# Top MLP on split float32r matmuls: hi/lo halves of W_top1 (second block), W_top2, h1 and a1 placed in retired layer buffers

A Trainium2 kernel in raw Bass, reviewed for correctness before it was run.

## The reference

~~~python
import numpy as np
import jax
import jax.numpy as jnp
def _softmax(x, axis=-1):
    return jax.nn.softmax(x, axis=axis)
def _gelu(x):
    return jax.nn.gelu(x, approximate=True)
def _silu(x):
    return jax.nn.silu(x)
def _sigmoid(x):
    return jax.nn.sigmoid(x)
def _layernorm(x, axis=-1, eps=1e-05):
    m = jnp.mean(x, axis=axis, keepdims=True)
    v = jnp.var(x, axis=axis, keepdims=True)
    return (x - m) / jnp.sqrt(v + eps)
def _scatter_add(tgt, idx, src, axis=0):
    return tgt.at[idx].add(src)
def _segment_sum(src, seg, n):
    return jax.ops.segment_sum(src, seg, n)
kernel_name = 'mk_dlrm_tower_d1_rec_r8_890407'
def setup_inputs(seed: int=0):
    np.random.seed(seed)
    _w = jnp.asarray
    def _rec_inputs():
        import jax
        import jax.numpy as jnp
        _tk = jax.random.key(seed)
        dense_ctx = jax.random.normal(jax.random.fold_in(_tk, 190), (512, 16), jnp.float32)
        ids = jnp.stack([jax.random.randint(jax.random.fold_in(_tk, 200 + f), (512,), 0, v, jnp.int32) for f, v in enumerate([1250, 125000, 125000, 125000, 12500, 12500, 1250, 1250, 125000, 12500, 12500, 125000, 12500, 1000, 125000, 1000, 12500, 125000, 1000, 12500, 1000, 1000, 1000, 1000, 1250, 1000, 1250, 1000, 1000, 1000, 1250, 1250])], axis=1)
        tbl_0 = 0.05 * jax.random.normal(jax.random.fold_in(_tk, 500 + 0), (1250, 32), jnp.float32)
        tbl_1 = 0.05 * jax.random.normal(jax.random.fold_in(_tk, 500 + 1), (125000, 32), jnp.float32)
        tbl_2 = 0.05 * jax.random.normal(jax.random.fold_in(_tk, 500 + 2), (125000, 32), jnp.float32)
        tbl_3 = 0.05 * jax.random.normal(jax.random.fold_in(_tk, 500 + 3), (125000, 32), jnp.float32)
        tbl_4 = 0.05 * jax.random.normal(jax.random.fold_in(_tk, 500 + 4), (12500, 32), jnp.float32)
        tbl_5 = 0.05 * jax.random.normal(jax.random.fold_in(_tk, 500 + 5), (12500, 32), jnp.float32)
        tbl_6 = 0.05 * jax.random.normal(jax.random.fold_in(_tk, 500 + 6), (1250, 32), jnp.float32)
        tbl_7 = 0.05 * jax.random.normal(jax.random.fold_in(_tk, 500 + 7), (1250, 32), jnp.float32)
        tbl_8 = 0.05 * jax.random.normal(jax.random.fold_in(_tk, 500 + 8), (125000, 32), jnp.float32)
        tbl_9 = 0.05 * jax.random.normal(jax.random.fold_in(_tk, 500 + 9), (12500, 32), jnp.float32)
        tbl_10 = 0.05 * jax.random.normal(jax.random.fold_in(_tk, 500 + 10), (12500, 32), jnp.float32)
        tbl_11 = 0.05 * jax.random.normal(jax.random.fold_in(_tk, 500 + 11), (125000, 32), jnp.float32)
        tbl_12 = 0.05 * jax.random.normal(jax.random.fold_in(_tk, 500 + 12), (12500, 32), jnp.float32)
        tbl_13 = 0.05 * jax.random.normal(jax.random.fold_in(_tk, 500 + 13), (1000, 32), jnp.float32)
        tbl_14 = 0.05 * jax.random.normal(jax.random.fold_in(_tk, 500 + 14), (125000, 32), jnp.float32)
        tbl_15 = 0.05 * jax.random.normal(jax.random.fold_in(_tk, 500 + 15), (1000, 32), jnp.float32)
        tbl_16 = 0.05 * jax.random.normal(jax.random.fold_in(_tk, 500 + 16), (12500, 32), jnp.float32)
        tbl_17 = 0.05 * jax.random.normal(jax.random.fold_in(_tk, 500 + 17), (125000, 32), jnp.float32)
        tbl_18 = 0.05 * jax.random.normal(jax.random.fold_in(_tk, 500 + 18), (1000, 32), jnp.float32)
        tbl_19 = 0.05 * jax.random.normal(jax.random.fold_in(_tk, 500 + 19), (12500, 32), jnp.float32)
        tbl_20 = 0.05 * jax.random.normal(jax.random.fold_in(_tk, 500 + 20), (1000, 32), jnp.float32)
        tbl_21 = 0.05 * jax.random.normal(jax.random.fold_in(_tk, 500 + 21), (1000, 32), jnp.float32)
        tbl_22 = 0.05 * jax.random.normal(jax.random.fold_in(_tk, 500 + 22), (1000, 32), jnp.float32)
        tbl_23 = 0.05 * jax.random.normal(jax.random.fold_in(_tk, 500 + 23), (1000, 32), jnp.float32)
        tbl_24 = 0.05 * jax.random.normal(jax.random.fold_in(_tk, 500 + 24), (1250, 32), jnp.float32)
        tbl_25 = 0.05 * jax.random.normal(jax.random.fold_in(_tk, 500 + 25), (1000, 32), jnp.float32)
        tbl_26 = 0.05 * jax.random.normal(jax.random.fold_in(_tk, 500 + 26), (1250, 32), jnp.float32)
        tbl_27 = 0.05 * jax.random.normal(jax.random.fold_in(_tk, 500 + 27), (1000, 32), jnp.float32)
        tbl_28 = 0.05 * jax.random.normal(jax.random.fold_in(_tk, 500 + 28), (1000, 32), jnp.float32)
        tbl_29 = 0.05 * jax.random.normal(jax.random.fold_in(_tk, 500 + 29), (1000, 32), jnp.float32)
        tbl_30 = 0.05 * jax.random.normal(jax.random.fold_in(_tk, 500 + 30), (1250, 32), jnp.float32)
        tbl_31 = 0.05 * jax.random.normal(jax.random.fold_in(_tk, 500 + 31), (1250, 32), jnp.float32)
        _rk = jax.random.fold_in(_tk, 7)
        W_top1 = 0.0606339 * jax.random.normal(jax.random.fold_in(_tk, 801), (272, 512), jnp.float32)
        W_top2 = 0.0441942 * jax.random.normal(jax.random.fold_in(_tk, 802), (512, 256), jnp.float32)
        W_top3 = 0.0625 * jax.random.normal(jax.random.fold_in(_tk, 803), (256, 1), jnp.float32)
        b_top1 = jnp.zeros((512,), jnp.float32)
        b_top2 = jnp.zeros((256,), jnp.float32)
        return (dense_ctx, ids, tbl_0, tbl_1, tbl_2, tbl_3, tbl_4, tbl_5, tbl_6, tbl_7, tbl_8, tbl_9, tbl_10, tbl_11, tbl_12, tbl_13, tbl_14, tbl_15, tbl_16, tbl_17, tbl_18, tbl_19, tbl_20, tbl_21, tbl_22, tbl_23, tbl_24, tbl_25, tbl_26, tbl_27, tbl_28, tbl_29, tbl_30, tbl_31, W_top1, b_top1, W_top2, b_top2, W_top3)
    dense_ctx, ids, tbl_0, tbl_1, tbl_2, tbl_3, tbl_4, tbl_5, tbl_6, tbl_7, tbl_8, tbl_9, tbl_10, tbl_11, tbl_12, tbl_13, tbl_14, tbl_15, tbl_16, tbl_17, tbl_18, tbl_19, tbl_20, tbl_21, tbl_22, tbl_23, tbl_24, tbl_25, tbl_26, tbl_27, tbl_28, tbl_29, tbl_30, tbl_31, W_top1, b_top1, W_top2, b_top2, W_top3 = _rec_inputs()
    def _L0_rec_setup():
        import jax, jax.numpy as jnp
        import numpy as np
        B, F, D = (512, 32, 32)
        LAYER_SIZE = [128, 128]
        def _cin_forward(inputs, filters):
            x0 = inputs
            prev = inputs
            outs = []
            for W in filters:
                z = jnp.einsum('bhd,bmd->bhmd', x0, prev)
                b, h, m, d = z.shape
                z = z.reshape(b, h * m, d)
                cur = jnp.einsum('bpd,pn->bnd', z, W[0])
                cur = jax.nn.relu(cur)
                prev = cur
                outs.append(cur)
            result = jnp.concatenate(outs, axis=1)
            return jnp.sum(result, axis=-1)
        key = jax.random.key(seed)
        k1, k2, k3 = jax.random.split(key, 3)
        inputs = jax.random.normal(k1, (B, F, D), dtype=jnp.float32)
        field_nums = [F] + LAYER_SIZE
        filter_0 = jax.random.normal(k2, (1, field_nums[0] * field_nums[0], field_nums[1]), dtype=jnp.float32) * 0.05
        filter_1 = jax.random.normal(k3, (1, field_nums[0] * field_nums[1], field_nums[2]), dtype=jnp.float32) * 0.05
        return {'inputs': inputs, 'filter_0': filter_0, 'filter_1': filter_1}
    _L0_rec_all = _L0_rec_setup()
    _L0_rec_in = {k: v for k, v in _L0_rec_all.items() if k in ('filter_0', 'filter_1')}
    del _L0_rec_all
    return {'dense_ctx': dense_ctx, 'ids': ids, 'tbl_0': tbl_0, 'tbl_1': tbl_1, 'tbl_2': tbl_2, 'tbl_3': tbl_3, 'tbl_4': tbl_4, 'tbl_5': tbl_5, 'tbl_6': tbl_6, 'tbl_7': tbl_7, 'tbl_8': tbl_8, 'tbl_9': tbl_9, 'tbl_10': tbl_10, 'tbl_11': tbl_11, 'tbl_12': tbl_12, 'tbl_13': tbl_13, 'tbl_14': tbl_14, 'tbl_15': tbl_15, 'tbl_16': tbl_16, 'tbl_17': tbl_17, 'tbl_18': tbl_18, 'tbl_19': tbl_19, 'tbl_20': tbl_20, 'tbl_21': tbl_21, 'tbl_22': tbl_22, 'tbl_23': tbl_23, 'tbl_24': tbl_24, 'tbl_25': tbl_25, 'tbl_26': tbl_26, 'tbl_27': tbl_27, 'tbl_28': tbl_28, 'tbl_29': tbl_29, 'tbl_30': tbl_30, 'tbl_31': tbl_31, 'W_top1': W_top1, 'b_top1': b_top1, 'W_top2': W_top2, 'b_top2': b_top2, 'W_top3': W_top3, 'L0_rec_filter_0': _L0_rec_in['filter_0'], 'L0_rec_filter_1': _L0_rec_in['filter_1']}
def reference(dense_ctx, ids, tbl_0, tbl_1, tbl_2, tbl_3, tbl_4, tbl_5, tbl_6, tbl_7, tbl_8, tbl_9, tbl_10, tbl_11, tbl_12, tbl_13, tbl_14, tbl_15, tbl_16, tbl_17, tbl_18, tbl_19, tbl_20, tbl_21, tbl_22, tbl_23, tbl_24, tbl_25, tbl_26, tbl_27, tbl_28, tbl_29, tbl_30, tbl_31, W_top1, b_top1, W_top2, b_top2, W_top3, L0_rec_filter_0, L0_rec_filter_1):
    import jax
    import jax.numpy as jnp
    def _L0_rec_ref(inputs, filter_0, filter_1):
        import jax, jax.numpy as jnp
        import numpy as np
        B, F, D = (512, 32, 32)
        LAYER_SIZE = [128, 128]
        def _cin_forward(inputs, filters):
            x0 = inputs
            prev = inputs
            outs = []
            for W in filters:
                z = jnp.einsum('bhd,bmd->bhmd', x0, prev)
                b, h, m, d = z.shape
                z = z.reshape(b, h * m, d)
                cur = jnp.einsum('bpd,pn->bnd', z, W[0])
                cur = jax.nn.relu(cur)
                prev = cur
                outs.append(cur)
            result = jnp.concatenate(outs, axis=1)
            return jnp.sum(result, axis=-1)
        return _cin_forward(inputs, (filter_0, filter_1))
    e = jnp.stack([tbl_0[ids[:, 0]], tbl_1[ids[:, 1]], tbl_2[ids[:, 2]], tbl_3[ids[:, 3]], tbl_4[ids[:, 4]], tbl_5[ids[:, 5]], tbl_6[ids[:, 6]], tbl_7[ids[:, 7]], tbl_8[ids[:, 8]], tbl_9[ids[:, 9]], tbl_10[ids[:, 10]], tbl_11[ids[:, 11]], tbl_12[ids[:, 12]], tbl_13[ids[:, 13]], tbl_14[ids[:, 14]], tbl_15[ids[:, 15]], tbl_16[ids[:, 16]], tbl_17[ids[:, 17]], tbl_18[ids[:, 18]], tbl_19[ids[:, 19]], tbl_20[ids[:, 20]], tbl_21[ids[:, 21]], tbl_22[ids[:, 22]], tbl_23[ids[:, 23]], tbl_24[ids[:, 24]], tbl_25[ids[:, 25]], tbl_26[ids[:, 26]], tbl_27[ids[:, 27]], tbl_28[ids[:, 28]], tbl_29[ids[:, 29]], tbl_30[ids[:, 30]], tbl_31[ids[:, 31]]], axis=1)
    z = _L0_rec_ref(e, L0_rec_filter_0, L0_rec_filter_1)
    z = z.reshape(z.shape[0], -1)
    h = jnp.concatenate([z, dense_ctx], axis=1)
    h = jnp.maximum(h @ W_top1 + b_top1, 0.0)
    h = jnp.maximum(h @ W_top2 + b_top2, 0.0)
    y = h @ W_top3
    return y
_drawn_inputs = setup_inputs
def setup_inputs(seed=0):
    import zlib
    import numpy as np
    out = dict(_drawn_inputs(seed))
    spreads = {'b_top1': (0.0, 0.432), 'b_top2': (0.0, 0.423)}
    factors = {'tbl_0': 5.844,
     'tbl_1': 6.294,
     'tbl_2': 5.84,
     'tbl_3': 6.175,
     'tbl_4': 5.98,
     'tbl_5': 5.976,
     'tbl_6': 6.192,
     'tbl_7': 6.382,
     'tbl_8': 5.933,
     'tbl_9': 6.174,
     'tbl_10': 5.99,
     'tbl_11': 6.07,
     'tbl_12': 6.333,
     'tbl_13': 6.006,
     'tbl_14': 6.258,
     'tbl_15': 5.945,
     'tbl_16': 5.934,
     'tbl_17': 6.024,
     'tbl_18': 5.974,
     'tbl_19': 5.743,
     'tbl_20': 5.589,
     'tbl_21': 6.279,
     'tbl_22': 6.007,
     'tbl_23': 6.174,
     'tbl_24': 6.567,
     'tbl_25': 6.182,
     'tbl_26': 5.928,
     'tbl_27': 5.877,
     'tbl_28': 6.042,
     'tbl_29': 6.025,
     'tbl_30': 6.646,
     'tbl_31': 5.858,
     'L0_rec_filter_1': 8.0}
    for name, (base, spread) in spreads.items():
        noise = np.random.default_rng([zlib.crc32(name.encode()), seed]).standard_normal(out[name].shape)
        drawn = base * np.exp(spread * noise) if base else spread * noise
        out[name] = jnp.asarray(drawn.astype(out[name].dtype))
    for name, factor in factors.items():
        out[name] = (out[name] * factor).astype(out[name].dtype)
    return out
~~~

## The kernel before

This version passed the check below.

~~~python
from contextlib import ExitStack
import numpy as np
import concourse.bass as bass
from concourse import mybir
F32 = mybir.dt.float32
F32R = mybir.dt.float32r
I32 = mybir.dt.int32
U32 = mybir.dt.uint32
ALU = mybir.AluOpType
ACT = mybir.ActivationFunctionType
AX = mybir.AxisListType
B, F, D, N, DENSE = 512, 32, 32, 128, 16
TOP1, TOP2 = 512, 256
P = 128
BT = P // D
TILES = B // BT
TG = 4
GROUPS = TILES // TG
COLS = TG * P
KP = 5
SH = P // F
BANK = 512
HB = BANK // N
NK = F // HB
RING = 6
SLOTS = 3
BUFS = 3
LASTK = KP - 1
WARM_UP = 22
W1_LOADS = 4
ACT_BANKS = ((0, 1, 3, 5, 6),) * TG
DVE_BANKS = tuple(tuple(k for k in range(NK) if k not in a) for a in ACT_BANKS)
ADD = 12
ADDS_LAST = ((0, 8), (8, 12))
HALVES = 2
def signals(banks, g, u, k):
    if k < 0:
        g, u, k = (g, u - 1, k + NK) if u else (g.plus(-1), TG - 1, k + NK)
    return g.times(sum(map(len, banks)), sum(map(len, banks[:u])) + sum(x <= k for x in banks[u]))
class Group:
    def __init__(self, i, r):
        self.i, self.r = (i if 0 <= r < SLOTS else i + r // SLOTS), r % SLOTS
    def plus(self, n):
        return Group(self.i, self.r + n)
    def times(self, k, add=0):
        return self.i * (SLOTS * k) + (self.r * k + add)
    def uses(self, k):
        return self.i * k + k
def wait(engine, semaphore, value):
    if not isinstance(value, int) or value > 0:
        engine.wait_ge(semaphore, value)
def over_groups(engine, body):
    body(Group(0, 0), 0)
    body(Group(0, 1), 1)
    loops = (GROUPS - 2) // SLOTS - 1
    with engine.Fori(0, loops) as i:
        for r in range(2, 2 + SLOTS):
            body(Group(i, r), None)
    for g in range(2 + SLOTS * loops, GROUPS):
        body(Group(g // SLOTS, g % SLOTS), g)
LAST = Group((GROUPS - 1) // SLOTS, (GROUPS - 1) % SLOTS)
def tower(nc, ids, bounds, copy_of, table, dense_t, w0a, w0b, w1, wt1, bt1, wt2, bt2, wt3, y):
    ctx = ExitStack()
    with ctx:
        def sb(name, shape, dt=F32):
            return ctx.enter_context(nc.sbuf_tensor(name, shape, dt))
        def sem(name):
            return ctx.enter_context(nc.semaphore(name))
        et = nc.dram_tensor("et_scratch", [2 * F, B * D], F32, kind="Internal").ap()
        ids_sb = sb("ids_sb", [P, TILES], I32)
        idf = sb("idf", [P, TILES])
        neg = sb("neg", [P, TILES])
        bounds_sb = sb("bounds_sb", [P, 3])
        rows = sb("rows", [P, TILES], U32)
        rows_now = sb("rows_now", [P, SLOTS, TG], U32)
        gat = sb("gat", [P, SLOTS, TG * D])
        es = sb("es", [P, SLOTS, TG, F])
        first = sb("first", [P, COLS])
        second = sb("second", [P, KP, COLS])
        z = sb("z", [P, KP, COLS])
        z_hi = sb("z_hi", [P, KP, COLS], F32R)
        z_lo = sb("z_lo", [P, KP, COLS], F32R)
        copy_sb = sb("copy_sb", [P, 2])
        c = sb("c", [P, COLS])
        c_hi = sb("c_hi", [P, SLOTS, COLS], F32R)
        c_lo = sb("c_lo", [P, SLOTS, COLS], F32R)
        w0_sum = sb("w0_sum", [P, KP, N])
        w0_hi = sb("w0_hi", [P, KP, N], F32R)
        w0_lo = sb("w0_lo", [P, KP, N], F32R)
        w1_hi = sb("w1_hi", [P, F, N], F32R)
        w1_lo = sb("w1_lo", [P, F, N], F32R)
        prod = sb("prod", [P, BUFS, F, N])
        csum = sb("csum", [P, N])
        c1 = sb("c1", [P, 2, N])
        ones_b = sb("ones_b", [P, BT])
        h0 = sb("h0", [P, B])
        h1 = sb("h1", [P, B])
        hd = sb("hd", [DENSE, B])
        wt1_sb = sb("wt1_sb", [P, 2, TOP1])
        wt1_d = sb("wt1_d", [DENSE, TOP1])
        bt1_sb = sb("bt1_sb", [P, TOP1 // P])
        wt2_sb = sb("wt2_sb", [P, TOP1 // P, TOP2])
        bt2_sb = sb("bt2_sb", [P, TOP2 // P])
        wt3_sb = sb("wt3_sb", [P, TOP2 // P])
        y_sb = sb("y_sb", [1, B])
        w1_raw = prod[:, 0, :, :]
        w0a_sb = prod[:, 1, 0:KP, :]
        w0b_sb = prod[:, 1, KP:2 * KP, :]
        a1 = z[:, 0:4, :]
        a2 = second[:, 0:2, :]
        ps_y = ctx.enter_context(nc.psum_tensor("ps_y", [P, RING, BANK], F32))
        ps_c = ctx.enter_context(nc.psum_tensor("ps_c", [P, COLS], F32))
        ps_h1 = ctx.enter_context(nc.psum_tensor("ps_h1", [P, B], F32))
        ids_in = sem("ids_in")
        w0_in = sem("w0_in")
        w1_in = [sem(f"w1_in{n}") for n in range(W1_LOADS)]
        top_in = sem("top_in")
        rows_step = sem("rows_step")
        w_ready = sem("w_ready")
        w1_hi_ready = sem("w1_hi_ready")
        w0_step = sem("w0_step")
        ones_zeroed = sem("ones_zeroed")
        rows_staged = sem("rows_staged")
        pool_passed = sem("pool_passed")
        sp_passed = sem("sp_passed")
        gathered = [sem(f"gathered{s}") for s in range(SLOTS)]
        et_written = sem("et_written")
        pairs_in = [sem(f"pairs_in{k}") for k in range(KP)]
        es_ready = sem("es_ready")
        z_ready = sem("z_ready")
        z_hi_ready = sem("z_hi_ready")
        z_lo_ready = sem("z_lo_ready")
        first_odd_z_lo = sem("first_odd_z_lo")
        l0_done = sem("l0_done")
        c_ready = sem("c_ready")
        c_hi_ready = sem("c_hi_ready")
        c_lo_ready = sem("c_lo_ready")
        first_c_hi = sem("first_c_hi")
        first_c = sem("first_c")
        first_c_lo = sem("first_c_lo")
        h0_done = sem("h0_done")
        y_ready = sem("y_ready")
        act_scaled = sem("act_scaled")
        dve_scaled = sem("dve_scaled")
        added = sem("added")
        reduced = sem("reduced")
        c1_ready = sem("c1_ready")
        h1_done = sem("h1_done")
        h1_copied = sem("h1_copied")
        mm_top = sem("mm_top")
        act_top = sem("act_top")
        y_out = sem("y_out")
        block = ctx.enter_context(nc.Block())
        def buffer_of(g, u):
            return (TG * g.r + u) % BUFS
        def before(g, u, n=1):
            return (g, u - n) if u >= n else (g.plus(-1), u + TG - n)
        def bank_of(g, u, k):
            return (NK * (TG * g.r + u) + k) % RING
        free = [ps_y[:, bank_of(LAST, TG - 1, k), :] for k in range(NK - RING, NK)]
        ps_a1, ps_a2 = free[:TOP1 // P], free[TOP1 // P:]
        @block.sync
        def _(sp):
            sp.dma_start(ids_sb[:, :], ids).then_inc(ids_in, 16)
            sp.dma_start(bounds_sb[:, :], bounds).then_inc(ids_in, 16)
            sp.dma_start(w0a_sb, w0a).then_inc(w0_in, 16)
            sp.dma_start(w0b_sb, w0b).then_inc(w0_in, 16)
            sp.dma_start(copy_sb[:, :], copy_of).then_inc(w0_in, 16)
            for n in range(W1_LOADS):
                fields = slice(n * F // W1_LOADS, (n + 1) * F // W1_LOADS)
                sp.dma_start(w1_raw[:, fields, :], w1.rearrange("(h m) n -> m h n", m=N)[:, fields, :]).then_inc(w1_in[n], 16)
            def pairs(g):
                cols = g.times(COLS)
                sp.wait_ge(gathered[g.r], g.uses(16 * TG))
                sp.sem_inc(sp_passed, 1)
                for copy in range(2):
                    here = et[copy * F:(copy + 1) * F, bass.ds(cols, COLS)].rearrange("f (b c) -> b f c", b=BT)
                    sp.dma_start(here, gat[:, g.r, :]).then_inc(et_written, 16)
                sp.wait_ge(et_written, g.times(32, 32))
                sp.sem_inc(sp_passed, 1)
                wait(sp, z_ready, g.times(KP))
                sp.sem_inc(sp_passed, 1)
                row = B * D
                lead = et[0:1, bass.ds(cols, COLS)]
                def shifted(rows_on, step):
                    return bass.AP(tensor=lead.tensor, offset=lead.offset + rows_on * row,
                                   ap=[[row, F], [step, SH], [1, COLS]])
                sp.dma_start(first[:, :], shifted(0, 0)).then_inc(pairs_in[0], 16)
                for k in range(KP):
                    sp.dma_start(second[:, k, :], shifted(SH * k, row if k < LASTK else 0)).then_inc(pairs_in[k], 16)
            pairs(Group(0, 0))
            for g in range(1, SLOTS):
                pairs(Group(0, g))
            sp.dma_start(wt1_sb[:, :, :], wt1[0:2 * P, :].rearrange("(k p) n -> p k n", p=P)).then_inc(top_in, 16)
            sp.dma_start(wt1_d[:, :], wt1[2 * P:2 * P + DENSE, :]).then_inc(top_in, 16)
            sp.dma_start(wt2_sb[:, :, :], wt2.rearrange("(k p) n -> p k n", p=P)).then_inc(top_in, 16)
            sp.dma_start(wt3_sb[:, :], wt3).then_inc(top_in, 16)
            sp.dma_start(bt1_sb[:, :], bt1).then_inc(top_in, 16)
            sp.dma_start(bt2_sb[:, :], bt2).then_inc(top_in, 16)
            sp.dma_start(hd[:, :], dense_t).then_inc(top_in, 16)
            def body(g, number):
                if number is None or number + SLOTS < GROUPS:
                    pairs(g.plus(SLOTS))
            over_groups(sp, body)
            sp.wait_ge(act_top, 7)
            sp.dma_start(y, y_sb[:, :]).then_inc(y_out, 16)
            sp.wait_ge(y_out, 16)
        @block.gpsimd
        def _(pool):
            def gather(g, tiles):
                if 0 in tiles:
                    stage(g)
                for u in tiles:
                    pool.indirect_dma_start(
                        out=gat[:, g.r, u * D:(u + 1) * D], out_offset=None, in_=table,
                        in_offset=bass.IndirectOffsetOnAxis(ap=rows_now[:, g.r, u:u + 1], axis=0),
                    ).then_inc(gathered[g.r], 16)
            def stage(g):
                if not isinstance(g.i, int) or g.i > 0:
                    pool.wait_ge(es_ready, g.times(1, 1 - SLOTS))
                    pool.wait_ge(et_written, g.times(32, 32 * (1 - SLOTS)))
                nc.gpsimd.tensor_copy(rows_now[:, g.r, :], rows[:, bass.ds(g.times(TG), TG)]).then_inc(rows_staged, 1)
                pool.wait_ge(rows_staged, g.times(1, 1))
                pool.sem_inc(pool_passed, 1)
            def split_z(g, k):
                pool.wait_ge(z_hi_ready, g.times(KP, k + 1))
                wait(pool, l0_done, g.times(1))
                nc.gpsimd.tensor_tensor(z_lo[:, k, :], z[:, k, :], z_hi[:, k, :].bitcast(F32),
                                        ALU.subtract).then_inc(z_lo_ready, 1)
            def add(g, u, start=0, end=ADD):
                last_bank = (2 * end - start - 1) // HB
                pool.wait_ge(act_scaled, signals(ACT_BANKS, g, u, last_bank))
                pool.wait_ge(dve_scaled, signals(DVE_BANKS, g, u, last_bank))
                buf = buffer_of(g, u)
                low, high = prod[:, buf, start:end, :], prod[:, buf, end:2 * end - start, :]
                nc.gpsimd.tensor_tensor(high, high, low, ALU.add).then_inc(added, 1)
            pool.wait_ge(rows_step, 5)
            for g in range(SLOTS):
                gather(Group(0, g), range(TG))
            for k in range(1, KP, 2):
                pool.wait_ge(z_hi_ready, k + 1)
                nc.gpsimd.tensor_tensor(z_lo[:, k, :], z[:, k, :], z_hi[:, k, :].bitcast(F32),
                                        ALU.subtract).then_inc(first_odd_z_lo, 1)
            pool.wait_ge(z_lo_ready, KP - KP // 2)
            pool.wait_ge(first_odd_z_lo, KP // 2)
            pool.sem_inc(z_lo_ready, KP // 2)
            def body(g, number):
                for u in range(TG):
                    if not (number == 0 and u == 0):
                        add(*before(g, u))
                    if u < 2 and (number is None or number + 1 < GROUPS):
                        split_z(g.plus(1), 2 * u)
                        split_z(g.plus(1), 2 * u + 1)
                    if u == 2 and (number is None or number + 1 < GROUPS):
                        split_z(g.plus(1), LASTK)
                    if u >= 2 and (number is None or number + SLOTS < GROUPS):
                        gather(g.plus(SLOTS), ((0, 1), (2, 3))[u - 2])
            over_groups(pool, body)
            add(LAST, TG - 1, *ADDS_LAST[0])
            pool.wait_ge(added, TILES)
            add(LAST, TG - 1, *ADDS_LAST[1])
        @block.scalar
        def _(act):
            def split_z(g, k):
                act.wait_ge(z_ready, g.times(KP, k + 1))
                wait(act, l0_done, g.times(1))
                nc.scalar.activation(z_hi[:, k, :], z[:, k, :], ACT.Copy,
                                     scale=copy_sb[:, 0:1] if k == LASTK else 1.0).then_inc(z_hi_ready, 1)
            def rectify(g, tiles=slice(0, TG), hi_ready=c_hi_ready, ready=c_ready):
                act.wait_ge(l0_done, g.times(1, 1))
                out = ps_c[:, :].rearrange("p (b u d) -> p b u d", u=TG, b=BT)[:, :, tiles, :]
                nc.scalar.activation(c_hi[:, g.r, :].rearrange("p (u b d) -> p b u d", u=TG, b=BT)[:, :, tiles, :],
                                     out, ACT.Relu).then_inc(hi_ready, 1)
                wait(act, h0_done, g.times(1))
                nc.scalar.activation(c[:, :].rearrange("p (b u d) -> p b u d", u=TG, b=BT)[:, :, tiles, :],
                                     out, ACT.Relu).then_inc(ready, 1)
            def scale(g, u, k):
                if k == ACT_BANKS[u][0]:
                    if u == 0:
                        act.wait_ge(es_ready, g.times(1, 1))
                    wait(act, reduced, g.times(TG * HALVES, (u + 1 - BUFS) * HALVES))
                act.wait_ge(y_ready, g.times(TG * NK, u * NK + k + 1))
                for j in range(HB):
                    h = HB * k + j
                    last = nc.scalar.activation(prod[:, buffer_of(g, u), h, :],
                                                ps_y[:, bank_of(g, u, k), j * N:(j + 1) * N], ACT.Copy,
                                                scale=es[:, g.r, u, h:h + 1])
                last.then_inc(act_scaled, 1)
            for k in range(NK):
                act.wait_ge(w1_in[k * W1_LOADS // NK], 16)
                nc.scalar.activation(w1_hi[:, k * HB:(k + 1) * HB, :], w1_raw[:, k * HB:(k + 1) * HB, :],
                                     ACT.Copy).then_inc(w1_hi_ready, 1)
            for k in range(KP):
                if k == LASTK:
                    act.wait_ge(w0_in, 48)
                split_z(Group(0, 0), k)
            rectify(Group(0, 0), slice(0, 1), first_c_hi, first_c)
            rectify(Group(0, 0), slice(1, TG))
            act.wait_ge(w_ready, 3)
            def body(g, number):
                more = number is None or number + 1 < GROUPS
                for u in range(TG):
                    for k in range(NK):
                        if k in ACT_BANKS[u]:
                            scale(g, u, k)
                        for (n, chunk), at in (Z_HI_AT_FIRST if number == 0 else Z_HI_AT).items():
                            if at == (u, k) and (number is None or number + n < GROUPS):
                                split_z(g.plus(n), chunk)
                        if more and (u, k) == (3, 1):
                            rectify(g.plus(1))
            Z_HI_AT_FIRST = {(1, 0): (0, 3), (1, 1): (0, 5), (1, 2): (0, 7), (1, 3): (1, 1), (1, 4): (1, 5), (2, 0): (3, 4), (2, 1): (3, 7)}
            Z_HI_AT = {(2, 0): (3, 4), (2, 1): (3, 7), (1, 2): (0, 2), (1, 3): (0, 5), (1, 4): (1, 5)}
            over_groups(act, body)
            for tiles in (range(TILES - 2), range(TILES - 2, TILES)):
                act.wait_ge(h1_done, tiles.stop)
                cols = slice(BT * tiles.start, BT * tiles.stop)
                nc.scalar.activation(h1[:, cols], ps_h1[:, cols], ACT.Copy).then_inc(h1_copied, 1)
            act.wait_ge(top_in, 7 * 16)
            for j in range(TOP1 // P):
                act.wait_ge(mm_top, j + 1)
                nc.scalar.activation(a1[:, j, :], ps_a1[j], ACT.Relu, bias=bt1_sb[:, j:j + 1]).then_inc(act_top, 1)
            for j in range(TOP2 // P):
                act.wait_ge(mm_top, 5 + j)
                nc.scalar.activation(a2[:, j, :], ps_a2[j], ACT.Relu, bias=bt2_sb[:, j:j + 1]).then_inc(act_top, 1)
            act.wait_ge(mm_top, 7)
            nc.scalar.activation(y_sb[:, :], ps_c[0:1, :], ACT.Copy).then_inc(act_top, 1)
        @block.vector
        def _(dve):
            dve.wait_ge(ids_in, 32)
            nc.vector.tensor_copy(idf[:, :], ids_sb[:, :]).then_inc(rows_step, 1)
            dve.wait_ge(rows_step, 1)
            nc.vector.tensor_scalar(neg[:, :], idf[:, :], 0.0, bounds_sb[:, 1:2], ALU.is_lt, ALU.mult).then_inc(rows_step, 1)
            dve.wait_ge(rows_step, 2)
            nc.vector.tensor_tensor(idf[:, :], idf[:, :], neg[:, :], ALU.add).then_inc(rows_step, 1)
            dve.wait_ge(rows_step, 3)
            nc.vector.tensor_scalar(neg[:, :], idf[:, :], 0.0, bounds_sb[:, 0:1], ALU.max, ALU.min).then_inc(rows_step, 1)
            dve.wait_ge(rows_step, 4)
            nc.vector.tensor_scalar(rows[:, :], neg[:, :], bounds_sb[:, 2:3], None, ALU.add).then_inc(rows_step, 1)
            nc.vector.memset(ones_b[:, :], 0.0).then_inc(ones_zeroed, 1)
            dve.wait_ge(ones_zeroed, 1)
            for b in range(BT):
                nc.vector.memset(ones_b[b * D:(b + 1) * D, b:b + 1], 1.0).then_inc(ones_zeroed, 1)
            dve.wait_ge(w0_in, 48)
            nc.vector.tensor_tensor(w0_sum[:, :, :], w0a_sb, w0b_sb, ALU.add).then_inc(w0_step, 1)
            dve.wait_ge(w0_step, 1)
            nc.vector.tensor_copy(w0_hi[:, :, :], w0_sum[:, :, :]).then_inc(w0_step, 1)
            dve.wait_ge(w0_step, 2)
            nc.vector.tensor_tensor(w0_lo[:, 0:LASTK, :], w0_sum[:, 0:LASTK, :], w0_hi[:, 0:LASTK, :].bitcast(F32),
                                    ALU.subtract).then_inc(w_ready, 1)
            nc.vector.scalar_tensor_tensor(out=w0_lo[:, LASTK, :], in0=w0_hi[:, LASTK, :].bitcast(F32), scalar=copy_sb[:, 1:2],
                                           in1=w0_sum[:, LASTK, :], op0=ALU.mult, op1=ALU.add).then_inc(w_ready, 1)
            def turn(g):
                dve.wait_ge(gathered[g.r], g.uses(16 * TG))
                nc.vector.transpose(es[:, g.r, :, :].rearrange("p u f -> p (u f)"), gat[:, g.r, :]).then_inc(es_ready, 1)
            def multiply(g, k):
                dve.wait_ge(pairs_in[k], g.times(32, 32) if k == 0 else g.times(16, 16))
                wait(dve, z_lo_ready, g.times(KP, k + 1 - KP))
                nc.vector.tensor_tensor(z[:, k, :], first[:, :], second[:, k, :], ALU.mult).then_inc(z_ready, 1)
            def split_c(g, tiles=slice(0, TG), ready=c_ready, lo_ready=c_lo_ready):
                dve.wait_ge(ready, g.times(1, 1))
                nc.vector.tensor_tensor(
                    c_lo[:, g.r, :].rearrange("p (u b d) -> p b u d", u=TG, b=BT)[:, :, tiles, :],
                    c[:, :].rearrange("p (b u d) -> p b u d", u=TG, b=BT)[:, :, tiles, :],
                    c_hi[:, g.r, :].bitcast(F32).rearrange("p (u b d) -> p b u d", u=TG, b=BT)[:, :, tiles, :],
                    ALU.subtract).then_inc(lo_ready, 1)
            def sum_h0(g):
                nc.vector.tensor_reduce(
                    h0[:, bass.ds(g.times(TG * BT), TG * BT)].rearrange("p (u b) -> p b u", u=TG),
                    c[:, :].rearrange("p (b u d) -> p b u d", u=TG, b=BT), AX.X, ALU.add).then_inc(h0_done, 1)
            def scale(g, u, k):
                if k == DVE_BANKS[u][0]:
                    if u == 0:
                        dve.wait_ge(es_ready, g.times(1, 1))
                    wait(dve, reduced, g.times(TG * HALVES, (u + 1 - BUFS) * HALVES))
                dve.wait_ge(y_ready, g.times(TG * NK, u * NK + k + 1))
                fields = slice(HB * k, HB * (k + 1))
                nc.vector.tensor_tensor(
                    prod[:, buffer_of(g, u), fields, :],
                    ps_y[:, bank_of(g, u, k), :].rearrange("p (h n) -> p h n", n=N),
                    es[:, g.r, u, fields].unsqueeze(2).to_broadcast([P, HB, N]), ALU.mult).then_inc(dve_scaled, 1)
            def reduce(g, u, half, start=ADD, additions=1):
                if half == 0:
                    dve.wait_ge(added, g.times(TG, u + additions))
                    dve.wait_ge(act_scaled, signals(ACT_BANKS, g, u, NK - 1))
                    dve.wait_ge(dve_scaled, signals(DVE_BANKS, g, u, NK - 1))
                    wait(dve, c1_ready, g.times(TG, u))
                maps = slice(half * N // HALVES, (half + 1) * N // HALVES)
                nc.vector.tensor_reduce(csum[:, maps], prod[:, buffer_of(g, u), start:F, maps].rearrange("p h n -> p n h"),
                                        AX.X, ALU.add).then_inc(reduced, 1)
            def rectify(g, u):
                dve.wait_ge(reduced, g.times(TG * HALVES, (u + 1) * HALVES))
                wait(dve, h1_done, g.times(TG, u - 1))
                nc.vector.tensor_scalar(c1[:, u % 2, :], csum[:, :], 0.0, None, ALU.max).then_inc(c1_ready, 1)
            for k in range(NK):
                dve.wait_ge(w1_hi_ready, k + 1)
                part = slice(k * HB, (k + 1) * HB)
                last = nc.vector.tensor_tensor(w1_lo[:, part, :], w1_raw[:, part, :],
                                               w1_hi[:, part, :].bitcast(F32), ALU.subtract)
            last.then_inc(w_ready, 1)
            turn(Group(0, 0))
            multiply(Group(0, 0), 0)
            multiply(Group(0, 0), 1)
            for k in range(0, KP, 2):
                dve.wait_ge(z_hi_ready, k + 1)
                nc.vector.tensor_tensor(z_lo[:, k, :], z[:, k, :], z_hi[:, k, :].bitcast(F32),
                                        ALU.subtract).then_inc(z_lo_ready, 1)
                for chunk in range(k + 2, min(k + 4, KP)):
                    multiply(Group(0, 0), chunk)
            split_c(Group(0, 0), slice(0, 1), first_c, first_c_lo)
            split_c(Group(0, 0), slice(1, TG))
            sum_h0(Group(0, 0))
            dve.wait_ge(z_lo_ready, KP)
            dve.wait_ge(w_ready, 3)
            Z_AT_FIRST = {(1, 0): (0, 2), (1, 1): (0, 4), (1, 2): (0, 6), (1, 3): (0, 7), (1, 4): (1, 3), (2, 0): (3, 0), (2, 1): (3, 3)}
            Z_AT = {(2, 0): (3, 0), (2, 1): (3, 3), (1, 2): (0, 0), (1, 3): (0, 3), (1, 4): (1, 3)}
            def body(g, number):
                more = number is None or number + 1 < GROUPS
                for u in range(TG):
                    for k in range(NK):
                        if k in DVE_BANKS[u]:
                            scale(g, u, k)
                        if k == 2 and not (number == 0 and u < 2):
                            reduce(*before(g, u, 2), 1)
                        if k == 4 and not (number == 0 and u < 2):
                            rectify(*before(g, u, 2))
                        if k == 6 and not (number == 0 and u == 0):
                            reduce(*before(g, u), 0)
                        for (n, chunk), at in (Z_AT_FIRST if number == 0 else Z_AT).items():
                            if at == (u, k) and (number is None or number + n < GROUPS):
                                multiply(g.plus(n), chunk)
                        if more and (u, k) == (2, 3):
                            turn(g.plus(1))
                        if more and (u, k) == (3, 3):
                            split_c(g.plus(1))
                        if more and (u, k) == (3, 5):
                            sum_h0(g.plus(1))
            over_groups(dve, body)
            reduce(LAST, TG - 2, 1)
            rectify(LAST, TG - 2)
            for half in range(HALVES):
                reduce(LAST, TG - 1, half, ADDS_LAST[-1][1], len(ADDS_LAST))
            rectify(LAST, TG - 1)
        @block.tensor
        def _(pe):
            def layer0(g, k, number=None):
                if k == 0:
                    wait(pe, c_ready, g.times(1))
                if number == 0 and k % 2:
                    pe.wait_ge(first_odd_z_lo, k // 2 + 1)
                elif number == 0:
                    pe.wait_ge(z_lo_ready, k // 2 + 1)
                else:
                    pe.wait_ge(z_lo_ready, g.times(KP, k + 1))
                if k == LASTK:
                    nc.tensor.matmul(ps_c[:, :], w0_lo[:, k, :], z_lo[:, k, :], start=False, stop=True).then_inc(l0_done, 1)
                    return
                nc.tensor.matmul(ps_c[:, :], w0_hi[:, k, :], z_hi[:, k, :], start=(k == 0), stop=False)
                nc.tensor.matmul(ps_c[:, :], w0_lo[:, k, :], z_hi[:, k, :], start=False, stop=False)
                nc.tensor.matmul(ps_c[:, :], w0_hi[:, k, :], z_lo[:, k, :], start=False, stop=False)
            def layer1(g, u, k, number):
                if number is None or number > 0 or NK * u + k >= RING:
                    wait(pe, act_scaled, signals(ACT_BANKS, g, u, k - RING))
                    wait(pe, dve_scaled, signals(DVE_BANKS, g, u, k - RING))
                out = ps_y[:, bank_of(g, u, k), :]
                hi, lo = (x[:, g.r, u * P:(u + 1) * P] for x in (c_hi, c_lo))
                w_hi, w_lo = (x[:, k * HB:(k + 1) * HB, :].rearrange("p h n -> p (h n)") for x in (w1_hi, w1_lo))
                nc.tensor.matmul(out, hi, w_hi, start=True, stop=False)
                nc.tensor.matmul(out, hi, w_lo, start=False, stop=False)
                if number == 0 and u == 0 and k == 0:
                    pe.wait_ge(first_c_lo, 1)
                elif k == 0 and u == (1 if number == 0 else 0):
                    pe.wait_ge(c_lo_ready, g.times(1, 1))
                nc.tensor.matmul(out, lo, w_hi, start=False, stop=True).then_inc(y_ready, 1)
            def sum_h1(g, u):
                pe.wait_ge(c1_ready, g.times(TG, u + 1))
                nc.tensor.matmul(ps_h1[:, bass.ds(g.times(TG * BT, u * BT), BT)], c1[:, u % 2, :], ones_b[:, :],
                                 start=True, stop=True).then_inc(h1_done, 1)
            pe.wait_ge(ones_zeroed, 1 + BT)
            pe.wait_ge(w_ready, 2)
            pe.wait_ge(es_ready, 1)
            for n in range(WARM_UP):
                nc.tensor.matmul(ps_y[:, 0, :], w0_hi[:, 0, :], w0_hi[:, 0:BANK // N, :].rearrange("p k n -> p (k n)"),
                                 start=True, stop=True)
            for k in range(KP):
                layer0(Group(0, 0), k, 0)
            pe.wait_ge(w_ready, 3)
            Z_USED_AT_FIRST = ((1, 4), (1, 7), (2, 2), (2, 5), (2, 7))
            Z_USED_AT = ((1, 1), (1, 4), (2, 1), (2, 4), (2, 6))
            def body(g, number):
                more = number is None or number + 1 < GROUPS
                z_used_at = Z_USED_AT_FIRST if number == 0 else Z_USED_AT
                for u in range(TG):
                    if number == 0 and u == 0:
                        pe.wait_ge(first_c_hi, 1)
                    elif u == (1 if number == 0 else 0):
                        pe.wait_ge(c_hi_ready, g.times(1, 1))
                    for k in range(NK):
                        layer1(g, u, k, number)
                        if more and (u, k) in z_used_at:
                            layer0(g.plus(1), z_used_at.index((u, k)))
                        if k == 3 and not (number == 0 and u < 3):
                            sum_h1(*before(g, u, 3))
            over_groups(pe, body)
            sum_h1(LAST, TG - 3)
            pe.wait_ge(top_in, 7 * 16)
            pe.wait_ge(h0_done, GROUPS)
            for j in range(TOP1 // P):
                pe.wait_ge(act_scaled, signals(ACT_BANKS, LAST, TG - 1, NK - RING + j))
                pe.wait_ge(dve_scaled, signals(DVE_BANKS, LAST, TG - 1, NK - RING + j))
                cols = slice(j * P, (j + 1) * P)
                nc.tensor.matmul(ps_a1[j], wt1_sb[:, 0, cols], h0[:, :], start=True, stop=False)
                nc.tensor.matmul(ps_a1[j], wt1_d[:, cols], hd[:, :], start=False, stop=False)
            pe.wait_ge(h1_copied, 1)
            sum_h1(LAST, TG - 2)
            sum_h1(LAST, TG - 1)
            pe.wait_ge(h1_copied, 2)
            for j in range(TOP1 // P):
                nc.tensor.matmul(ps_a1[j], wt1_sb[:, 1, j * P:(j + 1) * P], h1[:, :],
                                 start=False, stop=True).then_inc(mm_top, 1)
            for k in range(TOP1 // P):
                pe.wait_ge(act_top, k + 1)
                for j in range(TOP2 // P):
                    last = nc.tensor.matmul(ps_a2[j], wt2_sb[:, k, j * P:(j + 1) * P], a1[:, k, :],
                                            start=(k == 0), stop=(k == TOP1 // P - 1))
                    if k == TOP1 // P - 1:
                        last.then_inc(mm_top, 1)
            for k in range(TOP2 // P):
                pe.wait_ge(act_top, TOP1 // P + k + 1)
                last = nc.tensor.matmul(ps_c[0:1, :], wt3_sb[:, k:k + 1], a2[:, k, :],
                                        start=(k == 0), stop=(k == TOP2 // P - 1))
            last.then_inc(mm_top, 1)
def pair_rows():
    a = np.full((F, SH, KP), F * F)
    b = np.full((F, SH, KP), F * F)
    for k in range(KP):
        for s in range(SH):
            dist = SH * k + (s if k < LASTK else 0)
            if k == LASTK and s == SH - 1:
                continue
            for h in range(F):
                m = (h + dist) % F
                if dist < F // 2 or (dist == F // 2 and h < F // 2):
                    a[h, s, k] = F * h + m
                    if dist:
                        b[h, s, k] = F * m + h
    return a.reshape(P, KP), b.reshape(P, KP)
def kernel(**inputs):
    import concourse.bacc as bacc
    from concourse.bass_utils import run_bass_kernel_spmd
    x = {name: np.asarray(a) for name, a in inputs.items()}
    tables = [x[f"tbl_{f}"] for f in range(F)]
    counts = np.array([t.shape[0] for t in tables])
    bases = np.cumsum(counts) - counts
    rows_a, rows_b = pair_rows()
    w0 = np.concatenate([x["L0_rec_filter_0"][0], np.zeros((1, N), np.float32)])
    arrays = {
        "ids": np.ascontiguousarray(x["ids"].reshape(TILES, BT, F).transpose(1, 2, 0).reshape(P, TILES)),
        "bounds": np.tile(np.stack([counts - 1, counts, bases], 1).astype(np.float32), (BT, 1)),
        "copy_of": np.tile(np.array([[0, 0], [1, 0], [0, -1], [0, 0]], np.float32), (F, 1)),
        "table": np.concatenate(tables),
        "dense_t": np.ascontiguousarray(x["dense_ctx"].T),
        "w0a": w0[rows_a],
        "w0b": w0[rows_b],
        "w1": np.ascontiguousarray(x["L0_rec_filter_1"][0]),
        "wt1": x["W_top1"],
        "bt1": np.ascontiguousarray(x["b_top1"].reshape(TOP1 // P, P).T),
        "wt2": x["W_top2"],
        "bt2": np.ascontiguousarray(x["b_top2"].reshape(TOP2 // P, P).T),
        "wt3": np.ascontiguousarray(x["W_top3"].reshape(TOP2 // P, P).T),
    }
    nc = bacc.Bacc("TRN2", target_bir_lowering=False, num_devices=1)
    args = [nc.dram_tensor(n, a.shape, mybir.dt.from_np(a.dtype), kind="ExternalInput").ap() for n, a in arrays.items()]
    y = nc.dram_tensor("y", (1, B), F32, kind="ExternalOutput").ap()
    tower(nc, *args, y)
    r = run_bass_kernel_spmd(nc, [arrays], core_ids=[0])
    return r.results[0]["y"].reshape(B, 1)
~~~

## The change

The tail of the kernel replaces the plain fp32 matmuls of the second W_top1 block and of W_top2 with three float32r products each: hi·hi, lo·hi and hi·lo. The weights are rounded on the Vector engine, and their remainders are taken on GpSimd during the last group, when both have room. The activations h1 and a1 are split as they leave PSUM. No new SBUF is needed, because the halves live in `z_hi`, `z_lo`, `w1_hi` and `w1_lo` once the earlier layers have finished with them.

~~~diff
--- before.py
+++ after.py
@@ -93,9 +93,8 @@
         csum = sb("csum", [P, N])
         c1 = sb("c1", [P, 2, N])
         ones_b = sb("ones_b", [P, BT])
         h0 = sb("h0", [P, B])
-        h1 = sb("h1", [P, B])
         hd = sb("hd", [DENSE, B])
         wt1_sb = sb("wt1_sb", [P, 2, TOP1])
         wt1_d = sb("wt1_d", [DENSE, TOP1])
         bt1_sb = sb("bt1_sb", [P, TOP1 // P])
@@ -106,9 +105,13 @@
         w1_raw = prod[:, 0, :, :]
         w0a_sb = prod[:, 1, 0:KP, :]
         w0b_sb = prod[:, 1, KP:2 * KP, :]
         a1 = z[:, 0:4, :]
+        a1_hi, a1_lo = (x[:, 0:TOP1 // P * HB, :].rearrange("p (k h) n -> p k (h n)", h=HB) for x in (w1_hi, w1_lo))
         a2 = second[:, 0:2, :]
+        wt2_hi, wt2_lo = (x[:, 0:2, :].rearrange("p a (k n) -> p (a k) n", n=TOP2) for x in (z_hi, z_lo))
+        wt1_hi, wt1_lo = z_hi[:, 2, :], z_lo[:, 2, :]
+        h1_hi, h1_lo = z_hi[:, 3, :], z_lo[:, 3, :]
         ps_y = ctx.enter_context(nc.psum_tensor("ps_y", [P, RING, BANK], F32))
         ps_c = ctx.enter_context(nc.psum_tensor("ps_c", [P, COLS], F32))
         ps_h1 = ctx.enter_context(nc.psum_tensor("ps_h1", [P, B], F32))
         ids_in = sem("ids_in")
@@ -145,9 +148,15 @@
         added = sem("added")
         reduced = sem("reduced")
         c1_ready = sem("c1_ready")
         h1_done = sem("h1_done")
-        h1_copied = sem("h1_copied")
+        h1_hi_ready = sem("h1_hi_ready")
+        h1_lo_ready = sem("h1_lo_ready")
+        top_hi_ready = sem("top_hi_ready")
+        top_lo_ready = sem("top_lo_ready")
+        a1_hi_ready = sem("a1_hi_ready")
+        a1_ready = sem("a1_ready")
+        a1_lo_ready = sem("a1_lo_ready")
         mm_top = sem("mm_top")
         act_top = sem("act_top")
         y_out = sem("y_out")
         block = ctx.enter_context(nc.Block())
@@ -201,9 +210,9 @@
             def body(g, number):
                 if number is None or number + SLOTS < GROUPS:
                     pairs(g.plus(SLOTS))
             over_groups(sp, body)
-            sp.wait_ge(act_top, 7)
+            sp.wait_ge(act_top, 3)
             sp.dma_start(y, y_sb[:, :]).then_inc(y_out, 16)
             sp.wait_ge(y_out, 16)
         @block.gpsimd
         def _(pool):
@@ -254,8 +263,12 @@
                     if u == 2 and (number is None or number + 1 < GROUPS):
                         split_z(g.plus(1), LASTK)
                     if u >= 2 and (number is None or number + SLOTS < GROUPS):
                         gather(g.plus(SLOTS), ((0, 1), (2, 3))[u - 2])
+                    if number == GROUPS - 1 and u >= 2:
+                        low, whole, high = ((wt2_lo, wt2_sb[:, :, :], wt2_hi), (wt1_lo, wt1_sb[:, 1, :], wt1_hi))[u - 2]
+                        pool.wait_ge(top_hi_ready, u - 1)
+                        nc.gpsimd.tensor_tensor(low, whole, high.bitcast(F32), ALU.subtract).then_inc(top_lo_ready, 1)
             over_groups(pool, body)
             add(LAST, TG - 1, *ADDS_LAST[0])
             pool.wait_ge(added, TILES)
             add(LAST, TG - 1, *ADDS_LAST[1])
@@ -313,13 +326,14 @@
             over_groups(act, body)
             for tiles in (range(TILES - 2), range(TILES - 2, TILES)):
                 act.wait_ge(h1_done, tiles.stop)
                 cols = slice(BT * tiles.start, BT * tiles.stop)
-                nc.scalar.activation(h1[:, cols], ps_h1[:, cols], ACT.Copy).then_inc(h1_copied, 1)
+                nc.scalar.activation(h1_hi[:, cols], ps_h1[:, cols], ACT.Copy).then_inc(h1_hi_ready, 1)
             act.wait_ge(top_in, 7 * 16)
             for j in range(TOP1 // P):
                 act.wait_ge(mm_top, j + 1)
-                nc.scalar.activation(a1[:, j, :], ps_a1[j], ACT.Relu, bias=bt1_sb[:, j:j + 1]).then_inc(act_top, 1)
+                nc.scalar.activation(a1_hi[:, j, :], ps_a1[j], ACT.Relu, bias=bt1_sb[:, j:j + 1]).then_inc(a1_hi_ready, 1)
+                nc.scalar.activation(a1[:, j, :], ps_a1[j], ACT.Relu, bias=bt1_sb[:, j:j + 1]).then_inc(a1_ready, 1)
             for j in range(TOP2 // P):
                 act.wait_ge(mm_top, 5 + j)
                 nc.scalar.activation(a2[:, j, :], ps_a2[j], ACT.Relu, bias=bt2_sb[:, j:j + 1]).then_inc(act_top, 1)
             act.wait_ge(mm_top, 7)
@@ -410,8 +424,12 @@
             split_c(Group(0, 0), slice(1, TG))
             sum_h0(Group(0, 0))
             dve.wait_ge(z_lo_ready, KP)
             dve.wait_ge(w_ready, 3)
+            def round_top(out, whole):
+                dve.wait_ge(top_in, 7 * 16)
+                dve.wait_ge(l0_done, GROUPS)
+                nc.vector.tensor_copy(out, whole).then_inc(top_hi_ready, 1)
             Z_AT_FIRST = {(1, 0): (0, 2), (1, 1): (0, 4), (1, 2): (0, 6), (1, 3): (0, 7), (1, 4): (1, 3), (2, 0): (3, 0), (2, 1): (3, 3)}
             Z_AT = {(2, 0): (3, 0), (2, 1): (3, 3), (1, 2): (0, 0), (1, 3): (0, 3), (1, 4): (1, 3)}
             def body(g, number):
                 more = number is None or number + 1 < GROUPS
@@ -427,8 +445,12 @@
                             reduce(*before(g, u), 0)
                         for (n, chunk), at in (Z_AT_FIRST if number == 0 else Z_AT).items():
                             if at == (u, k) and (number is None or number + n < GROUPS):
                                 multiply(g.plus(n), chunk)
+                        if number == GROUPS - 1 and (u, k) == (1, 3):
+                            round_top(wt2_hi, wt2_sb[:, :, :])
+                        if number == GROUPS - 1 and (u, k) == (2, 3):
+                            round_top(wt1_hi, wt1_sb[:, 1, :])
                         if more and (u, k) == (2, 3):
                             turn(g.plus(1))
                         if more and (u, k) == (3, 3):
                             split_c(g.plus(1))
@@ -439,8 +461,14 @@
             rectify(LAST, TG - 2)
             for half in range(HALVES):
                 reduce(LAST, TG - 1, half, ADDS_LAST[-1][1], len(ADDS_LAST))
             rectify(LAST, TG - 1)
+            dve.wait_ge(h1_hi_ready, 2)
+            nc.vector.tensor_tensor(h1_lo, ps_h1[:, :], h1_hi.bitcast(F32), ALU.subtract).then_inc(h1_lo_ready, 1)
+            for j in range(TOP1 // P):
+                dve.wait_ge(a1_ready, j + 1)
+                nc.vector.tensor_tensor(a1_lo[:, j, :], a1[:, j, :], a1_hi[:, j, :].bitcast(F32),
+                                        ALU.subtract).then_inc(a1_lo_ready, 1)
         @block.tensor
         def _(pe):
             def layer0(g, k, number=None):
                 if k == 0:
@@ -509,24 +537,33 @@
                 pe.wait_ge(dve_scaled, signals(DVE_BANKS, LAST, TG - 1, NK - RING + j))
                 cols = slice(j * P, (j + 1) * P)
                 nc.tensor.matmul(ps_a1[j], wt1_sb[:, 0, cols], h0[:, :], start=True, stop=False)
                 nc.tensor.matmul(ps_a1[j], wt1_d[:, cols], hd[:, :], start=False, stop=False)
-            pe.wait_ge(h1_copied, 1)
+            pe.wait_ge(h1_hi_ready, 1)
             sum_h1(LAST, TG - 2)
             sum_h1(LAST, TG - 1)
-            pe.wait_ge(h1_copied, 2)
+            pe.wait_ge(top_lo_ready, 2)
+            pe.wait_ge(h1_hi_ready, 2)
             for j in range(TOP1 // P):
-                nc.tensor.matmul(ps_a1[j], wt1_sb[:, 1, j * P:(j + 1) * P], h1[:, :],
-                                 start=False, stop=True).then_inc(mm_top, 1)
+                nc.tensor.matmul(ps_a1[j], wt1_hi[:, j * P:(j + 1) * P], h1_hi, start=False, stop=False)
+                nc.tensor.matmul(ps_a1[j], wt1_lo[:, j * P:(j + 1) * P], h1_hi, start=False, stop=False)
+            pe.wait_ge(h1_lo_ready, 1)
+            for j in range(TOP1 // P):
+                nc.tensor.matmul(ps_a1[j], wt1_hi[:, j * P:(j + 1) * P], h1_lo, start=False, stop=True).then_inc(mm_top, 1)
             for k in range(TOP1 // P):
-                pe.wait_ge(act_top, k + 1)
+                pe.wait_ge(a1_hi_ready, k + 1)
                 for j in range(TOP2 // P):
-                    last = nc.tensor.matmul(ps_a2[j], wt2_sb[:, k, j * P:(j + 1) * P], a1[:, k, :],
-                                            start=(k == 0), stop=(k == TOP1 // P - 1))
+                    cols = slice(j * P, (j + 1) * P)
+                    nc.tensor.matmul(ps_a2[j], wt2_hi[:, k, cols], a1_hi[:, k, :], start=(k == 0), stop=False)
+                    nc.tensor.matmul(ps_a2[j], wt2_lo[:, k, cols], a1_hi[:, k, :], start=False, stop=False)
+                pe.wait_ge(a1_lo_ready, k + 1)
+                for j in range(TOP2 // P):
+                    last = nc.tensor.matmul(ps_a2[j], wt2_hi[:, k, j * P:(j + 1) * P], a1_lo[:, k, :],
+                                            start=False, stop=(k == TOP1 // P - 1))
                     if k == TOP1 // P - 1:
                         last.then_inc(mm_top, 1)
             for k in range(TOP2 // P):
-                pe.wait_ge(act_top, TOP1 // P + k + 1)
+                pe.wait_ge(act_top, k + 1)
                 last = nc.tensor.matmul(ps_c[0:1, :], wt3_sb[:, k:k + 1], a2[:, k, :],
                                         start=(k == 0), stop=(k == TOP2 // P - 1))
             last.then_inc(mm_top, 1)
 def pair_rows():
~~~

## The check

The check is the build for the chip, then a run in the instruction-level simulator with its race detector on. The run must end, and the outputs must be finite and agree with the reference within bounds. The ways it can end:

A. it passes
B. a data race: two accesses to the same memory (SBUF, PSUM or DRAM) that nothing orders, a PSUM bank conflict among them
C. a semaphore race: a wait that different increments can meet, or an increment or clear that is not ordered with a wait and can change what the wait sees
D. deadlock or hang: instructions wait on each other for ever, whether the build finds the cycle, the simulator stops, or the run times out
E. NaN or inf turns up in an output or on the way
F. wrong values: finite, but they differ from the reference by more than the check allows
G. a read of memory that was never written or still holds another tile's data, or an access out of bounds
H. the build refuses the kernel: no space, an operand or instruction that the hardware rules do not allow, or a check of the builder such as low-precision accumulation
I. the chip stops the program with an error

## The review, before the run

**Reuse of `z_hi` and `z_lo` (highest risk).** `wt2_hi/lo` take chunks 0–1, `wt1_hi/lo` chunk 2 and `h1_hi/lo` chunk 3.
- The last readers are layer 0 of group 31, issued by PE inside group 30, and GpSimd's `split_z(31, k)`.
- `round_top` waits `dve.wait_ge(l0_done, GROUPS)`. `l0_done` rises once for group 0 before the bodies and once in each of bodies 0–30, which makes 32. The wait therefore needs group 31's final layer-0 matmul.
- PE waits on `z_lo_ready` for every chunk before that matmul. This also covers GpSimd's reads of `z_hi` and writes of `z_lo`, and ACT's `z_hi` writes through `z_hi_ready`.
- Nothing rewrites these chunks afterwards: every `multiply` and `split_z` in body 31 is cut off by `number + n < GROUPS` or `number + 1 < GROUPS`.
- GpSimd writes the low halves after `top_hi_ready` 1 and 2, so it inherits both the `l0_done` order and `top_in` ≥ 112 (7 DMAs × 16).
- ACT writes `h1_hi` after `h1_done` ≥ 126, and it already passed `l0_done` ≥ 32 in `rectify`. DVE writes `h1_lo` after `h1_hi_ready` 2.

**Reuse of `w1_hi` and `w1_lo`.** `a1_hi/lo` occupy fields 0–15. ACT writes `a1_hi` only after `mm_top` ≥ j+1, which PE signals after all layer-1 matmuls. DVE writes `a1_lo` after `a1_ready`, which sits downstream of that. `a1` in `z` and `a2` in `second` keep their old order.

**PSUM.**
- LAST has r = 1, so `ps_a1` is banks 4, 5, 0, 1 and `ps_a2` is banks 2, 3.
- The first writes to `ps_a1` keep their `act_scaled`/`dve_scaled` waits. The `ps_a2` writes follow the last `c1_ready`, hence every scale.
- DVE's new read of `ps_h1` follows `h1_hi_ready` 2, so PE's last `sum_h1` and both ACT copies are done.
- ACT reads `ps_a1[j]` twice after its closing matmul, and PE never writes that bank again.
- Of the tail's matmuls into each `ps_a1` and `ps_a2` bank, only the first has `start=True`. `sum_h1` clears bits only in its own bank.

**Counts.**
- `h1_hi_ready` reaches 2, `top_hi_ready` and `top_lo_ready` 2, `h1_lo_ready` 1, and `a1_hi_ready`, `a1_ready` and `a1_lo_ready` 4 each.
- `mm_top` goes 4, then 5 and 6, then 7, matching ACT's waits. `act_top` is now 2 + 1 = 3, matching `sp.wait_ge(act_top, 3)` and PE's `k + 1`.
- Each of these semaphores is incremented only by compute instructions of one engine, which finish in order, so no wait can be met by a different increment.

**Deadlock.**
- GpSimd at u = 2 first runs `add(31, 1)`, which already needs DVE's bank 4 of tile 1, after `round_top` at (1, 3). At u = 3 the second rounding at (2, 3) likewise precedes the scale its add needs.
- The new waits ahead of `add(LAST, 3)` need only work DVE has finished by then.
- The tail chain is acyclic: DVE `rectify` → PE `sum_h1` → ACT `h1_hi` → DVE `h1_lo` → PE → ACT `a1_hi`/`a1` → DVE `a1_lo` → PE → ACT `a2`.
- `number == GROUPS - 1` is reached, because groups 29–31 run outside the `Fori` with integer numbers.

**Shapes and dtypes.**
- `"p a (k n) -> p (a k) n"` gives [128, 4, 256], with strides 512 and 256 that merge. `"p (k h) n -> p k (h n)"` gives [128, 4, 512].
- Every new matmul has float32r on both sides, and every producer writes through a float32r view, as `w0_hi` and `z_lo` already do.
- DVE's `h1_lo` has one PSUM input only. GpSimd touches SBUF only. SBUF use falls by `h1`.
- No reference to `h1` or `h1_copied` remains.

**Numerics.** Only lo·lo and the rounding of lo are dropped, the same scheme layer 1 already passes with. `a1_hi` and `a1` come from the same PSUM bank and bias, so the remainder is consistent.

**Least trusted place.** `ps_a1[j]` now mixes fp32 and float32r matmuls in one accumulation group, and `.bitcast(F32)` is applied to a rearranged view. Both keep 4-byte elements and an fp32 accumulator, and no rule at hand forbids either.

Chances: A 91%, B 3%, C 1%, D 1%, E 0.5%, F 1.5%, G 0.5%, H 1.5%, I 0%.

Forecast: A

## The result

The version passed the check.

## Why

The pass fits an order that the code gives for each reused buffer. The slips below were not run.

**`z_hi` and `z_lo` as weight halves.** `l0_done` rises once before the bodies and once in each of bodies 0 to 30, so `dve.wait_ge(l0_done, GROUPS)` needs 32, which is group 31's last layer-0 matmul. PE issues that matmul only after its `z_lo_ready` waits, and these cover GpSimd's reads of `z_hi` and its writes of `z_lo`. The low weight halves inherit the order through `top_hi_ready`, and `top_in` at 7 × 16 covers the weight loads. `h1_hi` in chunk 3 is also safe, because ACT passed `l0_done` at 32 in `rectify` during body 30.

**Where the rounding sits.** `round_top` runs in body 31, after everything it waits for has been issued. Suppose the first call stood at (1, 3) of body 30.
- In code order, DVE's wait comes before its scale of bank 4 of tile 1.
- PE's `layer1` for tile 2, bank 2 comes before `layer0` chunk 4 at (2, 6).
- DVE would wait for `l0_done` 32, which that chunk supplies. PE would wait for DVE's bank 4, since 2 − `RING` reaches back to it. Neither could move.

In body 31 GpSimd is safe as well. At u = 2 it first runs `add` for tile 1, which needs DVE's bank 4, and DVE scales that after the first rounding. Tile 2 and the second rounding repeat the pattern.

**`w1_hi` and `w1_lo` as a1 halves.** ACT writes `a1_hi` after `act.wait_ge(mm_top, j + 1)`. PE signals `mm_top` after all its layer-1 matmuls. DVE's `a1_lo` write follows `a1_ready`, which is later still.

**`ps_h1`.** `dve.wait_ge(h1_hi_ready, 2)` means that both ACT copies are finished, and the second copy waited for `h1_done` 128. A wait for 1 would let DVE read the bank while PE wrote the last two tiles.

**Counts.** `act_top` now rises three times: two `a2` writes and the final copy. SP waits for 3 and PE for `k + 1`. Keeping the old 7 in SP would have hung the run at the end.

**Accumulation and numbers.** Of the tail's matmuls into each `ps_a1` bank, only the `wt1_sb[:, 0, cols]` one has `start=True`. Of those into each `ps_a2` bank, only the hi·hi product at k = 0 has it. Setting `start=(k == 0)` on the `a1_lo` product would have discarded k = 0's first two products. The three products leave out only lo·lo and the rounding of the low halves, the scheme layer 1 already used in the version that passed.

**Not settled.** One pass gives neither the numerical margin nor the speed. It does not show which new waits are strictly needed. DVE's `l0_done` wait may be redundant, since `split_c` for group 31 already waited for a `c_ready` that follows `l0_done` 32.

## On a chip

The pass leaves open whether the chip's float32r rounding, and its mixing with fp32 matmuls in one `ps_a1` group, stay within the same error; nothing shown measures this. The PSUM page of the Trainium skill says that two engines on one bank and quadrant at once raise an error, and here the code's semaphores keep DVE, ACT and PE apart on `ps_h1` and `ps_a1`. No run on a chip is shown.

## The review in hindsight

The forecast was right. The deciding step was the count of `l0_done` to 32, together with the finding that no layer-0 split rewrites the `z_hi` and `z_lo` chunks in body 31. It then placed GpSimd's two new waits against the `add` calls just before them, which settled GpSimd's part of the deadlock question, and gave each new semaphore's final count.

One link was left unstated. DVE reads `a1_hi[:, j, :]` after waiting only for `a1_ready`, never for `a1_hi_ready`. The order rests on ACT finishing the `a1_hi` activation before the `a1` activation that follows it. The review listed both semaphores' counts without saying this. `split_c` in the earlier passing version does the same: it waits for `c_ready` and reads `c_hi`.

The place it trusted least, fp32 and float32r matmuls in one group plus `.bitcast(F32)` on a rearranged view, caused no refusal and no failing value.

## What to carry to other kernels

When retired buffers take new data, find one semaphore value that follows the last reader and the last writer of the old data, and count that value out over prologue, loop and tail. Then place each new wait against the work its own engine still owes to others, because the same wait one group earlier can close a cycle. When a semaphore changes its meaning, recount every wait on it, the final store's included. When one product becomes several, check that, within each accumulation group that has a bank to itself, only the first matmul carries the start flag.
